# A change to a kernel

A Trainium2 kernel in raw Bass. Each change is traced through the code before it is run; then its result is given, and at the end why.

## The inputs

From the reference program:

~~~python
kernel_name = 'mk_adj_resnorm_d1_adj_r2_10e70f'
_drawn_inputs = setup_inputs
def setup_inputs(seed: int=0):
    np.random.seed(seed)
    _w = jnp.asarray
    def _rec_inputs():
        import jax
        import jax.numpy as jnp
        _gk = jax.random.key(seed)
        x = 7.22e-05 + 1 * jax.random.normal(jax.random.fold_in(_gk, 1), (64, 128, 256), jnp.float32)
        _a = jax.random.bernoulli(jax.random.fold_in(_gk, 2), 0.125, (128, 128))
        _a = jnp.logical_or(_a, jnp.swapaxes(_a, -1, -2))
        _a = jnp.logical_or(_a, jnp.eye(128, dtype=bool))
        _af = _a.astype(jnp.float32)
        _af = _af * jax.random.uniform(jax.random.fold_in(_gk, 3), (128, 128), jnp.float32, 0.05, 0.00390622)
        adj = _af
        return (x, adj)
    x, adj = _rec_inputs()
    def _L0_gnn_setup():
        import jax, jax.numpy as jnp
        import numpy as np
        B, N, D, T = (64, 128, 256, 3)
        def _lin(v, W, b):
            return jnp.einsum('...i,oi->...o', v, W) + b
        key = jax.random.key(seed)
        ks = jax.random.split(key, 12)
        s2 = 1.0 / np.sqrt(2 * D)
        s1 = 1.0 / np.sqrt(D)
        return {'x': jax.random.normal(ks[0], (B, N, D), jnp.float32), 'in_mat': jax.random.uniform(ks[1], (N, N), jnp.float32) / N, 'out_mat': jax.random.uniform(ks[2], (N, N), jnp.float32) / N, 'w3_w': jax.random.normal(ks[3], (D, 2 * D), jnp.float32) * s2, 'w3_b': jnp.zeros((D,), jnp.float32), 'u3_w': jax.random.normal(ks[4], (D, D), jnp.float32) * s1, 'u3_b': jnp.zeros((D,), jnp.float32), 'w4_w': jax.random.normal(ks[5], (D, 2 * D), jnp.float32) * s2, 'w4_b': jnp.zeros((D,), jnp.float32), 'w5_w': jax.random.normal(ks[6], (D, 2 * D), jnp.float32) * s2, 'w5_b': jnp.zeros((D,), jnp.float32), 'u5_w': jax.random.normal(ks[7], (D, D), jnp.float32) * s1, 'u5_b': jnp.zeros((D,), jnp.float32)}
    _L0_gnn_all = _L0_gnn_setup()
    _L0_gnn_in = {k: v for k, v in _L0_gnn_all.items() if k in ('w3_w', 'w3_b', 'u3_w', 'u3_b', 'w4_w', 'w4_b', 'w5_w', 'w5_b', 'u5_w', 'u5_b')}
    del _L0_gnn_all
    return {'x': x, 'adj': adj, 'L0_gnn_w3_w': _L0_gnn_in['w3_w'], 'L0_gnn_w3_b': _L0_gnn_in['w3_b'], 'L0_gnn_u3_w': _L0_gnn_in['u3_w'], 'L0_gnn_u3_b': _L0_gnn_in['u3_b'], 'L0_gnn_w4_w': _L0_gnn_in['w4_w'], 'L0_gnn_w4_b': _L0_gnn_in['w4_b'], 'L0_gnn_w5_w': _L0_gnn_in['w5_w'], 'L0_gnn_w5_b': _L0_gnn_in['w5_b'], 'L0_gnn_u5_w': _L0_gnn_in['u5_w'], 'L0_gnn_u5_b': _L0_gnn_in['u5_b']}
def setup_inputs(seed=0):
    import zlib
    import numpy as np
    out = dict(_drawn_inputs(seed))
    spreads = {'L0_gnn_w3_b': (0.0, 0.442),
     'L0_gnn_u3_b': (0.0, 0.387),
     'L0_gnn_w4_b': (0.0, 0.8),
     'L0_gnn_w5_b': (0.0, 0.1),
     'L0_gnn_u5_b': (0.0, 0.1)}
    factors = {'L0_gnn_w4_w': 3.296}
    for name, (base, spread) in spreads.items():
        noise = np.random.default_rng([zlib.crc32(name.encode()), seed]).standard_normal(out[name].shape)
        drawn = base * np.exp(spread * noise) if base else spread * noise
        out[name] = jnp.asarray(drawn.astype(out[name].dtype))
    for name, factor in factors.items():
        out[name] = (out[name] * factor).astype(out[name].dtype)
    return out
~~~

## The kernel

This version passes the check below. Parts that the changes do not touch are left out, as marked.

~~~python
from contextlib import ExitStack
import concourse.bass as bass
from concourse import mybir
F32 = mybir.dt.float32
F32R = mybir.dt.float32r
# ... lines 6 to 12 stand in the diff
    B, N, D = x.shape
    ROWS = 512
    GB = ROWS // N
    C = D // P
# ... lines 17 to 28 stand in the diff
    ctx = ExitStack()
    with ctx:
        def sb(name, shape, dt=F32):
            return ctx.enter_context(nc.sbuf_tensor(name, shape, dt))
        def ps(name):
            return ctx.enter_context(nc.psum_tensor(name, [P, 2, ROWS], F32))
        def sem(name):
            return ctx.enter_context(nc.semaphore(name))
        ident = sb("ident", [P, P])
        neg_half = sb("neg_half", [P, GB])
        wide = [sb(f"wide{k}", [P, C, 2 * D]) for k in range(3)]
        square = [sb(f"square{k}", [P, C, D]) for k in range(2)]
        wsum = [sb(f"wsum{k}", [P, C, D]) for k in range(3)]
        adj_in = sb("adj_in", [P, N])
        bias_rows = sb("bias_rows", [5 * C, P])
        bias_in = sb("bias_in", [P, 5, C])
        bias = sb("bias", [P, 3, C])
        wt_hi = [sb(f"wt_hi{k}", [P, C, D], F32R) for k in range(5)]
        wt_lo = [sb(f"wt_lo{k}", [P, C, D], F32R) for k in range(5)]
# ... lines 48 to 69 stand in the diff
        rh = sb("rh", [P, C, ROWS])
# ... lines 71 to 77 stand in the diff
            return t[:, :, h * HALF:(h + 1) * HALF]
        def by_chunk(bank):
            return bank.rearrange("p (c r) -> p c r", c=C)
        def by_batch(bank):
            return bank.rearrange("p (b d) -> p b d", b=HB)
        w_loaded = [sem(f"w_loaded{k}") for k in range(5)]
        adj_loaded, bias_loaded = sem("adj_loaded"), sem("bias_loaded")
        ident_zero, ident_ready, neg_half_ready = sem("ident_zero"), sem("ident_ready"), sem("neg_half_ready")
        adjT_ready = sem("adjT_ready")
        wsum_ready, bias_ready = sem("wsum_ready"), sem("bias_ready")
# ... lines 88 to 100 stand in the diff
        neg_mean_ready = [sem(f"neg_mean_ready{q}") for q in range(SLOTS)]
# ... lines 102 to 107 stand in the diff
        a_hi_ready = sem("a_hi_ready")
        a_lo_ready = sem("a_lo_ready")
        u_ready = sem("u_ready")
        u_copied = sem("u_copied")
        rpre_ready = sem("rpre_ready")
        rsum_ready = sem("rsum_ready")
        r_ready = sem("r_ready")
        zpre_ready = sem("zpre_ready")
        z_ready = sem("z_ready")
        rh_ready = sem("rh_ready")
        rh_hi_ready = sem("rh_hi_ready")
        rh_lo_ready = sem("rh_lo_ready")
        vpre_ready = sem("vpre_ready")
        v_ready = sem("v_ready")
# ... lines 122 to 183 stand in the diff
                nc.tensor.matmul(dst, lhs_lo, rhs_hi, start=first, stop=False, skip_group_check=True)
                nc.tensor.matmul(dst, lhs_hi, rhs_lo, start=False, stop=False, skip_group_check=True)
                return nc.tensor.matmul(dst, lhs_hi, rhs_hi, start=False, stop=last, skip_group_check=True)
            def dense(dst, k, oc, hi, lo, start, stop):
                for kc in range(C):
                    cols = slice(oc * P, (oc + 1) * P)
# ... lines 190 to 220 stand in the diff
                pe.wait_ge(hT_hi_ready, C * frames(i, j))
# ... lines 222 to 249 stand in the diff
                    dense(ps_uz, W3, oc, aT_hi, aT_lo, False, True).then_inc(zpre_ready, 1)
# ... lines 251 to 260 stand in the diff
                pe.wait_ge(rh_hi_ready, C * frames(i, j))
                pe.wait_ge(rh_lo_ready, C * frames(i, j))
                for oc in range(C):
                    dense(ps_v, U5, oc, rh_hi, rh_lo, False, True).then_inc(vpre_ready, 1)
            def transpose_weight(k):
                if k in (U3, U5):
                    pe.wait_ge(w_loaded[k], DMA)
                    src = square[k - U3]
                else:
                    pe.wait_ge(wsum_ready, (W4, W3, W5).index(k) + 1)
                    src = wsum[k]
                dst = wt_bank[k].rearrange("p (c o) -> p c o", c=C)
                for kc in range(C):
                    for oc in range(C):
                        done = nc.tensor.transpose(dst[:, kc, oc * P:(oc + 1) * P],
                                                   src[:, oc, kc * P:(kc + 1) * P], ident[:, :])
                done.then_inc(wt_transposed, 1)
# ... lines 278 to 284 stand in the diff
                transpose_weight(U3)
                pe.wait_ge(adjT_ready, 1)
                aggregate(0, 0)
                transpose_weight(W4)
                weight_ready(U3)
                u_product(0, 0)
                pe.wait_ge(bias_loaded, 5 * DMA)
                nc.tensor.transpose(bias_bank, bias_rows[:, :],
                                    ident[0:5 * C, 0:5 * C]).then_inc(bias_transposed, 1)
# ... lines 294 to 300 stand in the diff
                transpose_weight(U5)
# ... lines 302 to 341 stand in the diff
            def h_high(i, j, c):
                if j < SLOTS:
                    act.wait_ge(xT_ready[j], i + 1)
                else:
                    act.wait_ge(h_ready, C * frames(i, j - SLOTS) - 1 + c)
                nc.scalar.copy(hT_hi[:, c, :], h_of(j)[:, c, :]).then_inc(hT_hi_ready, 1)
            def copy_u(i, j):
                for oc in range(C):
                    act.wait_ge(u_ready, C * frames(i, j) - 1 + oc)
                    nc.scalar.copy(u_sb[:, oc, :], ps_uz[:, oc, :]).then_inc(u_copied, 1)
            def tanh_v(i, j):
                for oc in range(C):
                    act.wait_ge(vpre_ready, C * frames(i, j) - 1 + oc)
                    nc.scalar.activation(ps_v[:, oc, :], ps_v[:, oc, :], ACT.Tanh,
# ... lines 356 to 381 stand in the diff
                if following:
                    split_first_half(*following)
            def weight_high(k):
                act.wait_ge(wt_transposed, PREPARED.index(k) + 1)
                nc.scalar.copy(wt_hi[k][:, :, :], wt_bank[k].rearrange("p (c o) -> p c o", c=C))\
                  .then_inc(wt_hi_ready, 1)
            act.dma_start(square[0][:, :, :], u3_w.rearrange("(c p) i -> p c i", p=P)).then_inc(w_loaded[U3], DMA)
            act.dma_start(square[1][:, :, :], u5_w.rearrange("(c p) i -> p c i", p=P)).then_inc(w_loaded[U5], DMA)
            for n, b in enumerate((w3_b, u3_b, w4_b, w5_b, u5_b)):
                act.dma_start(bias_rows[C * n:C * (n + 1), :], b.rearrange("(c p) -> c p", p=P)).then_inc(bias_loaded, DMA)
            act.wait_ge(adj_transposed, 1)
            nc.scalar.copy(adjT[:, :], adj_bank).then_inc(adjT_ready, 1)
            weight_high(U3)
            for c in range(C):
                h_high(0, 0, c)
            for hf in range(2):
                a_high(0, 0, hf)
            weight_high(W4)
            copy_u(0, 0)
            act.wait_ge(bias_transposed, 1)
            nc.scalar.copy(bias_in[:, :, :], bias_bank.rearrange("p (n c) -> p n c", c=C)).then_inc(bias_copied, 1)
            weight_high(W3)
            weight_high(W5)
            weight_high(U5)
# ... lines 406 to 442 stand in the diff
                                        ALU.subtract).then_inc(a_lo_ready, 1)
            def v_minus_h(i, j, c):
                dve.wait_ge(v_ready, C * frames(i, j) - 1 + c)
                nc.vector.tensor_tensor(dz[:, c, :], ps_v[:, c, :], h_of(j)[:, c, :],
# ... lines 447 to 466 stand in the diff
                nc.vector.tensor_tensor(rh_lo[:, c, :], rh[:, c, :], f32(rh_hi[:, c, :]),
                                        ALU.subtract).then_inc(rh_lo_ready, 1)
            def h_low(i, j, c):
# ... lines 470 to 476 stand in the diff
                if before:
                    bi, bj = frame_before(i, j)
                    v_minus_h(bi, bj, 0)
                    times_z(bi, bj, 0)
                    v_minus_h(bi, bj, 1)
                    new_h(bi, bj, 0)
                    times_z(bi, bj, 1)
                add_u(i, j, 0)
                if before:
                    new_h(bi, bj, 1)
                add_u(i, j, 1)
                for c in range(C):
                    if following:
                        h_low(*following, c)
# ... lines 491 to 500 stand in the diff
            def sum_halves(k):
                dve.wait_ge(w_loaded[k], DMA)
                nc.vector.tensor_tensor(wsum[k][:, :, :], wide[k][:, :, 0:D], wide[k][:, :, D:2 * D],
                                        ALU.add).then_inc(wsum_ready, 1)
            def weight_low(k):
                dve.wait_ge(wt_hi_ready, PREPARED.index(k) + 1)
                nc.vector.tensor_tensor(wt_lo[k][:, :, :], wt_bank[k].rearrange("p (c o) -> p c o", c=C),
                                        f32(wt_hi[k][:, :, :]), ALU.subtract).then_inc(wt_lo_ready, 1)
            transpose_x(0, 0)
            weight_low(U3)
            for c in range(C):
                h_low(0, 0, c)
            sum_halves(W4)
            for hf in range(2):
                a_low(0, 0, hf)
            weight_low(W4)
            sum_halves(W3)
            dve.wait_ge(bias_copied, 1)
            for b, (l, r) in ((BZ, (0, 1)), (BR, (2, 1)), (BV, (3, 4))):
                nc.vector.tensor_tensor(bias[:, b, :], bias_in[:, l, :], bias_in[:, r, :],
                                        ALU.add).then_inc(bias_ready, 1)
            weight_low(W3)
            sum_halves(W5)
# ... lines 524 to 586 stand in the diff
    import numpy as np
    import concourse.bacc as bacc
    from concourse.bass_utils import run_bass_kernel_spmd
    nc = bacc.Bacc("TRN2", target_bir_lowering=False, num_devices=1)
    arrays, args = {}, []
# ... lines 592 to 599 left out
~~~

## The check

Each version is built for the chip and then run in the instruction-level simulator with its race detector on. The run must end, and the outputs must be finite and agree with the reference within bounds. A version can fail by a data race, a semaphore race, a deadlock, NaN or inf, wrong values, a read of memory that it has not written, or a refusal by the build. The simulator fills memory that was never written with NaN and refuses most reads of bytes that still belong to an earlier tile.

## Change 1, to the kernel above

~~~diff
--- before.py
+++ after.py
@@ -6,7 +6,7 @@
 ALU = mybir.AluOpType
 ACT = mybir.ActivationFunctionType
 STEPS = 3
-SLOTS = 2
+SLOTS = 4
 P = 128
 EPS = 1e-5
 def build(nc, x, adj, w3_w, w3_b, u3_w, u3_b, w4_w, w4_b, w5_w, w5_b, u5_w, u5_b, out):
@@ -17,12 +17,12 @@
     HB = GB // 2
     HALF = ROWS // 2
     FR = STEPS * SLOTS
-    PAIRS = B // (GB * SLOTS)
+    ROUNDS = B // (GB * SLOTS)
     BLK = 32
     QUADS = P // BLK
     NBLK = ROWS // BLK
     DMA = 16
-    assert N == P and C == 2 and GB == 4 and PAIRS * GB * SLOTS == B
+    assert N == P and C == 2 and GB == 4 and ROUNDS * GB * SLOTS == B
     x_rows = x.rearrange("b n d -> n b d")
     x_blocks = x.rearrange("b n d -> (b n) d").rearrange("(k r) (c q f) -> q r c k f", r=BLK, c=C, f=BLK)
     out_rows = out.rearrange("b n d -> n b d")
@@ -48,22 +48,22 @@
         adjT = sb("adjT", [P, N])
         W3, W4, W5, U3, U5 = range(5)
         BZ, BR, BV = range(3)
-        x_in = [sb(f"x_in{q}", [P, GB, D]) for q in range(SLOTS)]
-        x_blk = [sb(f"x_blk{q}", [P, C, NBLK, BLK]) for q in range(SLOTS)]
         xT = [sb(f"xT{q}", [P, C, ROWS]) for q in range(SLOTS)]
-        x_res = [sb(f"x_res{q}", [P, GB, D]) for q in range(SLOTS)]
-        y = [sb(f"y{q}", [P, GB, D]) for q in range(SLOTS)]
         hT = [sb(f"hT{q}", [P, C, ROWS]) for q in range(SLOTS)]
-        z = [sb(f"z{q}", [P, C, ROWS]) for q in range(SLOTS)]
+        hn = [sb(f"hn{q}", [P, C, GB, P]) for q in range(SLOTS)]
         stats = [sb(f"stats{q}", [P, GB, 6]) for q in range(SLOTS)]
         meanvar = [sb(f"meanvar{q}", [P, GB, 2]) for q in range(SLOTS)]
         var_eps = [sb(f"var_eps{q}", [P, GB]) for q in range(SLOTS)]
         neg_mean = [sb(f"neg_mean{q}", [P, GB]) for q in range(SLOTS)]
         rstd = [sb(f"rstd{q}", [P, GB]) for q in range(SLOTS)]
         shift = [sb(f"shift{q}", [P, GB]) for q in range(SLOTS)]
+        x_in = [sb(f"x_in{k}", [P, GB, D]) for k in range(2)]
+        x_blk = [sb(f"x_blk{k}", [P, C, NBLK, BLK]) for k in range(2)]
+        hb = [sb(f"hb{k}", [P, C, GB, QUADS, BLK]) for k in range(2)]
+        z = [sb(f"z{k}", [P, C, ROWS]) for k in range(2)]
+        y = [sb(f"y{k}", [P, GB, D]) for k in range(2)]
         hT_hi = sb("hT_hi", [P, C, ROWS], F32R)
         hT_lo = sb("hT_lo", [P, C, ROWS], F32R)
-        hn = sb("hn", [P, GB, D])
         aT_hi = sb("aT_hi", [P, C, ROWS], F32R)
         aT_lo = sb("aT_lo", [P, C, ROWS], F32R)
         u_sb = sb("u_sb", [P, C, ROWS])
@@ -71,7 +71,7 @@
         rh_hi = sb("rh_hi", [P, C, ROWS], F32R)
         rh_lo = sb("rh_lo", [P, C, ROWS], F32R)
         dz = sb("dz", [P, C, ROWS])
-        ps_v, ps_uz, ps_a, ps_tr = ps("ps_v"), ps("ps_uz"), ps("ps_a"), ps("ps_tr")
+        ps_v, ps_uz, ps_a, ps_r = ps("ps_v"), ps("ps_uz"), ps("ps_a"), ps("ps_r")
         def f32(t):
             return t.bitcast(F32)
         def half(t, h):
@@ -88,13 +88,12 @@
         bias_transposed, bias_copied = sem("bias_transposed"), sem("bias_copied")
         adj_transposed = sem("adj_transposed")
         wt_transposed, wt_hi_ready, wt_lo_ready = sem("wt_transposed"), sem("wt_hi_ready"), sem("wt_lo_ready")
-        x_loaded = [sem(f"x_loaded{q}") for q in range(SLOTS)]
-        stored = [sem(f"stored{q}") for q in range(SLOTS)]
-        blocks_loaded = [sem(f"blocks_loaded{q}") for q in range(SLOTS)]
+        x_loaded = [sem(f"x_loaded{k}") for k in range(2)]
+        blocks_loaded = [sem(f"blocks_loaded{k}") for k in range(2)]
+        stored = [sem(f"stored{k}") for k in range(2)]
         xT_ready = [sem(f"xT_ready{q}") for q in range(SLOTS)]
-        x_kept = [sem(f"x_kept{q}") for q in range(SLOTS)]
-        h_out = [sem(f"h_out{q}") for q in range(SLOTS)]
-        y_ready = [sem(f"y_ready{q}") for q in range(SLOTS)]
+        xh_ready = [sem(f"xh_ready{q}") for q in range(SLOTS)]
+        moved = [sem(f"moved{q}") for q in range(SLOTS)]
         stats_ready = [sem(f"stats_ready{q}") for q in range(SLOTS)]
         meanvar_ready = [sem(f"meanvar_ready{q}") for q in range(SLOTS)]
         var_eps_ready = [sem(f"var_eps_ready{q}") for q in range(SLOTS)]
@@ -102,6 +101,8 @@
         rstd_ready = [sem(f"rstd_ready{q}") for q in range(SLOTS)]
         shift_ready = [sem(f"shift_ready{q}") for q in range(SLOTS)]
         normed = [sem(f"normed{q}") for q in range(SLOTS)]
+        hb_ready = sem("hb_ready")
+        y_transposed = sem("y_transposed")
         hT_hi_ready = sem("hT_hi_ready")
         hT_lo_ready = sem("hT_lo_ready")
         a_ready = sem("a_ready")
@@ -122,62 +123,88 @@
         d_ready = sem("d_ready")
         zd_ready = sem("zd_ready")
         h_ready = sem("h_ready")
-        h_transposed = sem("h_transposed")
-        hn_ready = sem("hn_ready")
-        LATER = FR - SLOTS
         pool_passed, dve_passed = sem("pool_passed"), sem("dve_passed")
         def frames(i, j):
             return FR * i + (j + 1)
-        def later(i, j):
-            return LATER * i + (j + 1 - SLOTS)
+        def moves(i, j):
+            return QUADS ** 2 * DMA * (STEPS * i + j // SLOTS + 1)
+        def turn(i, q):
+            return SLOTS // 2 * i + (q // 2 + 1)
         def frame_before(i, j):
             return (i, j - 1) if j > 0 else (i - 1, FR - 1)
         def h_of(j):
             return xT[j] if j < SLOTS else hT[j % SLOTS]
         PREPARED = (U3, W4, W3, W5, U5)
-        wt_bank = {U3: ps_tr[:, 0, :], W4: ps_v[:, 0, :], W3: ps_v[:, 1, :], W5: ps_a[:, 0, :], U5: ps_a[:, 1, :]}
-        adj_bank = ps_tr[:, 1, 0:N]
-        bias_bank = ps_tr[:, 1, N:N + 5 * C]
+        wt_bank = {U3: ps_r[:, 0, :], W4: ps_v[:, 0, :], W3: ps_v[:, 1, :], W5: ps_a[:, 0, :], U5: ps_a[:, 1, :]}
+        adj_bank = ps_r[:, 1, 0:N]
+        bias_bank = ps_r[:, 1, N:N + 5 * C]
         block = ctx.enter_context(nc.Block())
         @block.sync
         def _(sp):
             def load_blocks(i, q):
                 for f in range(QUADS):
-                    sp.dma_start(x_blk[q][f * BLK:(f + 1) * BLK, :, :, :],
+                    sp.dma_start(x_blk[q % 2][f * BLK:(f + 1) * BLK, :, :, :],
                                  x_blocks[f, :, :, bass.ds((SLOTS * i + q) * NBLK, NBLK), :])\
-                      .then_inc(blocks_loaded[q], DMA)
+                      .then_inc(blocks_loaded[q % 2], DMA)
+            def load_rows(i, q):
+                sp.dma_start(x_in[q % 2][:, :, :],
+                             x_rows[:, bass.ds((SLOTS * i + q) * GB, GB), :]).then_inc(x_loaded[q % 2], DMA)
+            def load(i, q):
+                oi, oq = (i, q - 2) if q >= 2 else (i - 1, q + 2)
+                sp.wait_ge(xT_ready[oq], oi + 1)
+                load_blocks(i, q)
+                sp.wait_ge(a_ready, 2 * frames(oi, oq))
+                load_rows(i, q)
+            def move(i, j):
+                sp.wait_ge(hb_ready, frames(i, j))
+                for n in range(QUADS):
+                    for f in range(QUADS):
+                        sp.dma_start(hn[j % SLOTS][n * BLK:(n + 1) * BLK, :, :, f * BLK:(f + 1) * BLK],
+                                     hb[j % 2][f * BLK:(f + 1) * BLK, :, :, n, :]).then_inc(moved[j % SLOTS], DMA)
+            def store(i, q):
+                sp.wait_ge(normed[q], GB * (i + 1))
+                sp.dma_start(out_rows[:, bass.ds((SLOTS * i + q) * GB, GB), :],
+                             y[q % 2][:, :, :]).then_inc(stored[q % 2], DMA)
+            def frame(i, j, carry):
+                if j < 2:
+                    load(i, j + 2)
+                if carry and 1 <= j <= SLOTS:
+                    store(i - 1, j - 1)
+                if carry or j > 0:
+                    move(*frame_before(i, j))
+            for k in range(2):
+                sp.sem_inc(stored[k], DMA)
             wide_in = [w3_w, w4_w, w5_w]
             sp.dma_start(adj_in[:, :], adj).then_inc(adj_loaded, DMA)
             load_blocks(0, 0)
-            sp.dma_start(x_in[0][:, :, :], x_rows[:, 0:GB, :]).then_inc(x_loaded[0], DMA)
+            load_rows(0, 0)
             for k in (W4, W3, W5):
                 sp.dma_start(wide[k][:, :, :],
                              wide_in[k].rearrange("(c p) i -> p c i", p=P)).then_inc(w_loaded[k], DMA)
             load_blocks(0, 1)
-            sp.dma_start(x_in[1][:, :, :], x_rows[:, GB:2 * GB, :]).then_inc(x_loaded[1], DMA)
-            def store(i, q):
-                sp.wait_ge(normed[q], GB * (i + 1))
-                sp.dma_start(out_rows[:, bass.ds((SLOTS * i + q) * GB, GB), :],
-                             y[q][:, :, :]).then_inc(stored[q], DMA)
-            def load(i, q):
-                sp.wait_ge(xT_ready[q], i)
-                load_blocks(i, q)
-                sp.wait_ge(x_kept[q], i)
-                sp.wait_ge(a_ready, 2 * frames(i - 1, q))
-                sp.dma_start(x_in[q][:, :, :],
-                             x_rows[:, bass.ds((SLOTS * i + q) * GB, GB), :]).then_inc(x_loaded[q], DMA)
-            load(1, 0)
-            load(1, 1)
-            with sp.Fori(1, PAIRS - 1) as i:
-                store(i - 1, 0)
-                load(i + 1, 0)
-                store(i - 1, 1)
-                load(i + 1, 1)
-            for i in (PAIRS - 2, PAIRS - 1):
-                store(i, 0)
-                store(i, 1)
-            for q in range(SLOTS):
-                sp.wait_ge(stored[q], DMA * PAIRS)
+            load_rows(0, 1)
+            EARLY = SLOTS + 1
+            for j in range(EARLY):
+                frame(0, j, False)
+            with sp.Fori(1, ROUNDS) as i:
+                load(i, 0)
+                load(i, 1)
+                for j in range(EARLY, FR):
+                    frame(i - 1, j, True)
+                for j in range(EARLY):
+                    frame(i, j, True)
+            last = ROUNDS - 1
+            for j in range(EARLY, FR):
+                frame(last, j, True)
+            for q in range(SLOTS - 1):
+                store(last, q)
+            for hf in range(2):
+                part = slice(hf * HB, (hf + 1) * HB)
+                sp.wait_ge(normed[SLOTS - 1], GB * last + HB * (hf + 1))
+                sp.dma_start(out_rows[:, B - GB + hf * HB:B - GB + (hf + 1) * HB, :],
+                             y[1][:, part, :]).then_inc(stored[1], DMA)
+            sp.wait_ge(stored[0], DMA * (SLOTS // 2 * ROUNDS + 1))
+            sp.wait_ge(stored[1], DMA * (SLOTS // 2 * ROUNDS + 2))
         @block.tensor
         def _(pe):
             def product(dst, lhs_hi, lhs_lo, rhs_hi, rhs_lo, first, last):
@@ -190,31 +217,19 @@
                     done = product(dst[:, oc, :], wt_hi[k][:, kc, cols], wt_lo[k][:, kc, cols],
                                    hi[:, kc, :], lo[:, kc, :], start and kc == 0, stop and kc == C - 1)
                 return done
-            def transpose_h(q, signal):
-                for b in range(GB):
-                    bank = by_batch(ps_tr[:, b // HB, :])
-                    for c in range(C):
-                        done = nc.tensor.transpose(bank[:, b % HB, c * P:(c + 1) * P],
-                                                   hT[q][:, c, b * N:(b + 1) * N], ident[:, :])
-                    if b % HB == HB - 1:
-                        done.then_inc(signal, 1)
-            def last_h(i, q, before):
-                pe.wait_ge(h_ready, C * frames(i, FR - SLOTS + q))
-                pe.wait_ge(rh_ready, C * before)
-                transpose_h(q, h_out[q])
             def aggregate(i, j):
-                src = x_in[j] if j < SLOTS else hn
+                q = j % SLOTS
                 if j < SLOTS:
-                    pe.wait_ge(x_loaded[j], DMA * (i + 1))
+                    pe.wait_ge(x_loaded[q % 2], DMA * turn(i, q))
+                else:
+                    pe.wait_ge(moved[q], moves(i, j - SLOTS))
                 for hf in range(2):
-                    if j >= SLOTS:
-                        pe.wait_ge(hn_ready, 2 * later(i, j) - 1 + hf)
                     bank = by_chunk(ps_a[:, hf, :])
                     for bb in range(HB):
                         b = hf * HB + bb
                         for c in range(C):
-                            feats = slice(c * P, (c + 1) * P)
-                            done = nc.tensor.matmul(bank[:, c, bb * N:(bb + 1) * N], src[:, b, feats],
+                            h_nodes = x_in[q % 2][:, b, c * P:(c + 1) * P] if j < SLOTS else hn[q][:, c, b, :]
+                            done = nc.tensor.matmul(bank[:, c, bb * N:(bb + 1) * N], h_nodes,
                                                     adjT[:, :], start=True, stop=True)
                     done.then_inc(a_ready, 1)
             def u_product(i, j):
@@ -222,28 +237,15 @@
                 pe.wait_ge(hT_lo_ready, C * frames(i, j))
                 for oc in range(C):
                     dense(ps_uz, U3, oc, hT_hi, hT_lo, True, True).then_inc(u_ready, 1)
-            def first_half(i, j, carry):
-                if j < SLOTS:
-                    if carry:
-                        last_h(i - 1, j, frames(i, j - 1))
-                    aggregate(i, j)
-                    if carry or j > 0:
-                        pe.wait_ge(z_ready, C * frames(i, j - 1))
-                    u_product(i, j)
-                else:
-                    pe.wait_ge(h_ready, C * frames(i, j - SLOTS))
-                    pe.wait_ge(rh_ready, C * frames(i, j - 1))
-                    transpose_h(j % SLOTS, h_transposed)
-                    pe.wait_ge(z_ready, C * frames(i, j - 1))
-                    u_product(i, j)
-                    aggregate(i, j)
-            def gate_r(i, j, carry):
+            def first_half(i, j):
+                aggregate(i, j)
+                pe.wait_ge(z_ready, C * frames(*frame_before(i, j)))
+                u_product(i, j)
+            def gate_r(i, j):
                 pe.wait_ge(a_hi_ready, 2 * frames(i, j))
                 pe.wait_ge(a_lo_ready, 2 * frames(i, j))
-                if j < SLOTS and carry:
-                    pe.wait_ge(y_ready[j], 2 * i)
-                for oc in range(C):
-                    dense(ps_tr, W4, oc, aT_hi, aT_lo, True, True).then_inc(rpre_ready, 1)
+                for oc in range(C):
+                    dense(ps_r, W4, oc, aT_hi, aT_lo, True, True).then_inc(rpre_ready, 1)
             def gate_z(i, j):
                 for oc in range(C):
                     pe.wait_ge(u_copied, C * frames(i, j) - 1 + oc)
@@ -251,10 +253,10 @@
             def value(i, j, carry):
                 for oc in range(C):
                     if carry or j > 0:
-                        pe.wait_ge(d_ready, C * frames(i, j - 1) - 1 + oc)
+                        pe.wait_ge(d_ready, C * frames(*frame_before(i, j)) - 1 + oc)
                     dense(ps_v, W5, oc, aT_hi, aT_lo, True, False)
             def second_half(i, j, carry):
-                gate_r(i, j, carry)
+                gate_r(i, j)
                 gate_z(i, j)
                 value(i, j, carry)
             def candidate(i, j):
@@ -278,7 +280,7 @@
             def weight_ready(k):
                 pe.wait_ge(wt_hi_ready, PREPARED.index(k) + 1)
                 pe.wait_ge(wt_lo_ready, PREPARED.index(k) + 1)
-            def first_pair():
+            def first_round():
                 pe.wait_ge(ident_ready, 1)
                 pe.wait_ge(adj_loaded, DMA)
                 nc.tensor.transpose(adj_bank, adj_in[:, :], ident[:, :]).then_inc(adj_transposed, 1)
@@ -294,7 +296,7 @@
                 transpose_weight(W3)
                 weight_ready(W4)
                 pe.wait_ge(bias_copied, 1)
-                gate_r(0, 0, False)
+                gate_r(0, 0)
                 transpose_weight(W5)
                 weight_ready(W3)
                 gate_z(0, 0)
@@ -302,40 +304,47 @@
                 weight_ready(W5)
                 value(0, 0, False)
                 weight_ready(U5)
-                first_half(0, 1, False)
+                first_half(0, 1)
                 candidate(0, 0)
                 for j in range(1, FR):
                     second_half(0, j, False)
                     if j < FR - 1:
-                        first_half(0, j + 1, False)
+                        first_half(0, j + 1)
                         candidate(0, j)
-            first_pair()
-            with pe.Fori(1, PAIRS) as i:
-                first_half(i, 0, True)
+            first_round()
+            with pe.Fori(1, ROUNDS) as i:
+                first_half(i, 0)
                 candidate(i - 1, FR - 1)
                 for j in range(FR):
                     second_half(i, j, True)
                     if j < FR - 1:
-                        first_half(i, j + 1, True)
+                        first_half(i, j + 1)
                         candidate(i, j)
-            last = PAIRS - 1
-            last_h(last, 0, frames(last, FR - 1))
-            candidate(last, FR - 1)
-            pe.wait_ge(y_ready[0], 2 * PAIRS)
-            last_h(last, 1, frames(last, FR - 1))
+            last = ROUNDS - 1
+            pe.wait_ge(rh_hi_ready, C * frames(last, FR - 1))
+            pe.wait_ge(rh_lo_ready, C * frames(last, FR - 1))
+            for hf in range(2):
+                for oc in range(C):
+                    cols = slice(oc * P, (oc + 1) * P)
+                    for kc in range(C):
+                        done = product(half(ps_v, hf)[:, oc, :], wt_hi[U5][:, kc, cols], wt_lo[U5][:, kc, cols],
+                                       half(rh_hi, hf)[:, kc, :], half(rh_lo, hf)[:, kc, :], False, kc == C - 1)
+                done.then_inc(vpre_ready, 1)
+            for hf in range(2):
+                pe.wait_ge(h_ready, C * frames(last, FR - 1) - 1 + hf)
+                bank = by_batch(ps_r[:, hf, :])
+                for bb in range(HB):
+                    b = hf * HB + bb
+                    for c in range(C):
+                        done = nc.tensor.transpose(bank[:, bb, c * P:(c + 1) * P],
+                                                   hT[SLOTS - 1][:, c, b * N:(b + 1) * N], ident[:, :])
+                done.then_inc(y_transposed, 1)
         @block.scalar
         def _(act):
             def split_first_half(i, j):
-                if j >= SLOTS:
-                    for hf in range(2):
-                        act.wait_ge(h_transposed, 2 * later(i, j) - 1 + hf)
-                        nc.scalar.copy(hn[:, hf * HB:(hf + 1) * HB, :],
-                                       by_batch(ps_tr[:, hf, :])).then_inc(hn_ready, 1)
-                    copy_u(i, j)
                 for hf in range(2):
                     a_high(i, j, hf)
-                if j < SLOTS:
-                    copy_u(i, j)
+                copy_u(i, j)
             def a_high(i, j, hf):
                 act.wait_ge(a_ready, 2 * frames(i, j) - 1 + hf)
                 nc.scalar.copy(half(aT_hi, hf), by_chunk(ps_a[:, hf, :])).then_inc(a_hi_ready, 1)
@@ -356,26 +365,27 @@
                                          bias=bias[:, BV, oc:oc + 1]).then_inc(v_ready, 1)
             def normalise(i, q):
                 act.wait_ge(shift_ready[q], i + 1)
+                act.wait_ge(stored[q % 2], DMA * turn(i, q))
                 for b in range(GB):
-                    nc.scalar.activation(y[q][:, b, :], y[q][:, b, :], ACT.Identity, bias=shift[q][:, b:b + 1],
+                    nc.scalar.activation(y[q % 2][:, b, :].rearrange("p (c f) -> p c f", c=C),
+                                         hn[q][:, :, b, :], ACT.Identity, bias=shift[q][:, b:b + 1],
                                          scale=rstd[q][:, b:b + 1]).then_inc(normed[q], 1)
             def frame(i, j, carry, following):
-                q = j % SLOTS
                 if carry or j > 0:
                     tanh_v(*frame_before(i, j))
-                if carry and j in (SLOTS, SLOTS + 1):
-                    normalise(i - 1, j - SLOTS)
+                if carry and j < SLOTS:
+                    normalise(i - 1, j)
                 for oc in range(C):
                     if following:
                         h_high(*following, oc)
                     act.wait_ge(rsum_ready, C * frames(i, j) - 1 + oc)
-                    nc.scalar.activation(ps_tr[:, oc, :], ps_tr[:, oc, :], ACT.Sigmoid,
+                    nc.scalar.activation(ps_r[:, oc, :], ps_r[:, oc, :], ACT.Sigmoid,
                                          bias=bias[:, BR, oc:oc + 1]).then_inc(r_ready, 1)
                 for oc in range(C):
                     act.wait_ge(zpre_ready, C * frames(i, j) - 1 + oc)
-                    if (carry or j >= SLOTS) and oc == 0:
-                        act.wait_ge(zd_ready, C * frames(i, j - SLOTS))
-                    nc.scalar.activation(z[q][:, oc, :], ps_uz[:, oc, :], ACT.Sigmoid,
+                    if (carry or j >= 2) and oc == 0:
+                        act.wait_ge(zd_ready, C * frames(i, j - 2))
+                    nc.scalar.activation(z[j % 2][:, oc, :], ps_uz[:, oc, :], ACT.Sigmoid,
                                          bias=bias[:, BZ, oc:oc + 1]).then_inc(z_ready, 1)
                     act.wait_ge(rh_ready, C * frames(i, j) - 1 + oc)
                     nc.scalar.copy(rh_hi[:, oc, :], rh[:, oc, :]).then_inc(rh_hi_ready, 1)
@@ -406,37 +416,48 @@
             act.wait_ge(bias_ready, 3)
             for j in range(FR - 1):
                 frame(0, j, False, (0, j + 1))
-            with act.Fori(1, PAIRS) as i:
+            with act.Fori(1, ROUNDS) as i:
                 frame(i - 1, FR - 1, False, (i, 0))
                 for j in range(FR - 1):
                     frame(i, j, True, (i, j + 1))
-            frame(PAIRS - 1, FR - 1, False, None)
-            tanh_v(PAIRS - 1, FR - 1)
-            for q in range(SLOTS):
-                normalise(PAIRS - 1, q)
+            last = ROUNDS - 1
+            frame(last, FR - 1, False, None)
+            normalise(last, 0)
+            for hf in range(2):
+                act.wait_ge(vpre_ready, C * frames(last, FR - 1) - 1 + hf)
+                for oc in range(C):
+                    v = half(ps_v, hf)[:, oc, :]
+                    nc.scalar.activation(v, v, ACT.Tanh, bias=bias[:, BV, oc:oc + 1]).then_inc(v_ready, 1)
+            normalise(last, 1)
+            normalise(last, 2)
+            q = SLOTS - 1
+            act.wait_ge(stored[1], DMA * turn(last, q))
+            for hf in range(2):
+                act.wait_ge(shift_ready[q], last + 1 + hf)
+                for b in range(hf * HB, (hf + 1) * HB):
+                    nc.scalar.activation(y[1][:, b, :], by_batch(ps_r[:, hf, :])[:, b % HB, :], ACT.Identity,
+                                         bias=shift[q][:, b:b + 1], scale=rstd[q][:, b:b + 1]).then_inc(normed[q], 1)
         @block.vector
         def _(dve):
-            def residual(i, q, carry):
-                dve.wait_ge(x_kept[q], i + 1)
-                if carry:
-                    dve.wait_ge(stored[q], DMA * i)
-                for hf in range(2):
-                    dve.wait_ge(h_out[q], 2 * i + hf + 1)
-                    part = slice(hf * HB, (hf + 1) * HB)
-                    nc.vector.tensor_tensor(y[q][:, part, :], by_batch(ps_tr[:, hf, :]), x_res[q][:, part, :],
-                                            ALU.add).then_inc(y_ready[q], 1)
             def statistics(i, q):
-                dve.wait_ge(y_ready[q], 2 * (i + 1))
+                dve.wait_ge(moved[q], moves(i, FR - SLOTS + q))
                 for b in range(GB):
-                    nc.vector.bn_stats(stats[q][:, b, :], y[q][:, b, :]).then_inc(stats_ready[q], 1)
+                    nc.vector.bn_stats(stats[q][:, b, :], hn[q][:, :, b, :]).then_inc(stats_ready[q], 1)
                 dve.wait_ge(stats_ready[q], GB * (i + 1))
                 dve.sem_inc(dve_passed, 1)
                 for b in range(GB):
                     nc.vector.bn_aggr(meanvar[q][:, b, :], stats[q][:, b, :]).then_inc(meanvar_ready[q], 1)
             def transpose_x(i, q):
-                dve.wait_ge(blocks_loaded[q], QUADS * DMA * (i + 1))
+                dve.wait_ge(blocks_loaded[q % 2], QUADS * DMA * turn(i, q))
                 nc.vector.transpose(xT[q][:, :, :].rearrange("p c r -> p (c r)"),
-                                    x_blk[q][:, :, :, :].rearrange("p c k f -> p (c k f)")).then_inc(xT_ready[q], 1)
+                                    x_blk[q % 2][:, :, :, :].rearrange("p c k f -> p (c k f)")).then_inc(xT_ready[q], 1)
+            def transpose_blocks(i, j, again):
+                dve.wait_ge(h_ready, C * frames(i, j))
+                if again:
+                    bi, bj = (i, j - 2) if j >= 2 else (i - 1, j - 2 + FR)
+                    dve.wait_ge(moved[bj % SLOTS], moves(bi, bj))
+                nc.vector.transpose(hb[j % 2][:, :, :, :, :].rearrange("p c b n f -> p (c b n f)"),
+                                    hT[j % SLOTS][:, :, :].rearrange("p c r -> p (c r)")).then_inc(hb_ready, 1)
             def a_low(i, j, hf):
                 dve.wait_ge(a_hi_ready, 2 * frames(i, j) - 1 + hf)
                 nc.vector.tensor_tensor(half(aT_lo, hf), by_chunk(ps_a[:, hf, :]), f32(half(aT_hi, hf)),
@@ -447,20 +468,24 @@
                                         ALU.subtract).then_inc(d_ready, 1)
             def times_z(i, j, c):
                 dve.wait_ge(d_ready, C * frames(i, j) - 1 + c)
-                nc.vector.tensor_tensor(dz[:, c, :], dz[:, c, :], z[j % SLOTS][:, c, :],
+                nc.vector.tensor_tensor(dz[:, c, :], dz[:, c, :], z[j % 2][:, c, :],
                                         ALU.mult).then_inc(zd_ready, 1)
             def new_h(i, j, c):
                 dve.wait_ge(zd_ready, C * frames(i, j) - 1 + c)
-                nc.vector.tensor_tensor(hT[j % SLOTS][:, c, :], dz[:, c, :], h_of(j)[:, c, :],
+                base = h_of(j)
+                if j >= FR - SLOTS:
+                    base = xT[j % SLOTS]
+                    dve.wait_ge(xh_ready[j % SLOTS], i + 1)
+                nc.vector.tensor_tensor(hT[j % SLOTS][:, c, :], dz[:, c, :], base[:, c, :],
                                         ALU.add).then_inc(h_ready, 1)
             def add_u(i, j, c):
                 dve.wait_ge(rpre_ready, C * frames(i, j) - 1 + c)
                 dve.wait_ge(u_copied, C * frames(i, j) - 1 + c)
-                nc.vector.tensor_tensor(ps_tr[:, c, :], ps_tr[:, c, :], u_sb[:, c, :],
+                nc.vector.tensor_tensor(ps_r[:, c, :], ps_r[:, c, :], u_sb[:, c, :],
                                         ALU.add).then_inc(rsum_ready, 1)
             def times_r(i, j, c):
                 dve.wait_ge(r_ready, C * frames(i, j) - 1 + c)
-                nc.vector.tensor_tensor(rh[:, c, :], ps_tr[:, c, :], h_of(j)[:, c, :],
+                nc.vector.tensor_tensor(rh[:, c, :], ps_r[:, c, :], h_of(j)[:, c, :],
                                         ALU.mult).then_inc(rh_ready, 1)
             def rh_low(i, j, c):
                 dve.wait_ge(rh_hi_ready, C * frames(i, j) - 1 + c)
@@ -470,7 +495,7 @@
                 dve.wait_ge(hT_hi_ready, C * frames(i, j) - 1 + c)
                 nc.vector.tensor_tensor(hT_lo[:, c, :], h_of(j)[:, c, :], f32(hT_hi[:, c, :]),
                                         ALU.subtract).then_inc(hT_lo_ready, 1)
-            def frame(i, j, carry, following, output, output_carry):
+            def frame(i, j, carry, following):
                 before = carry or j > 0
                 if following and following[1] < SLOTS:
                     transpose_x(*following)
@@ -491,10 +516,12 @@
                     times_r(i, j, c)
                 rh_low(i, j, 0)
                 rh_low(i, j, 1)
-                if carry and j in (1, 2):
-                    statistics(i - 1, j - 1)
-                if output:
-                    residual(*output, output_carry)
+                if before:
+                    transpose_blocks(bi, bj, carry or bj >= 2)
+                if j == FR - 1:
+                    statistics(i, 0)
+                elif carry and j < SLOTS - 1:
+                    statistics(i - 1, j + 1)
                 if following:
                     for hf in range(2):
                         a_low(*following, hf)
@@ -524,63 +551,71 @@
             weight_low(W5)
             weight_low(U5)
             for j in range(FR - 1):
-                frame(0, j, False, (0, j + 1), None, False)
-            with dve.Fori(1, PAIRS) as i:
-                frame(i - 1, FR - 1, False, (i, 0), (i - 1, 0), True)
+                frame(0, j, False, (0, j + 1))
+            with dve.Fori(1, ROUNDS) as i:
+                frame(i - 1, FR - 1, True, (i, 0))
                 for j in range(FR - 1):
-                    frame(i, j, True, (i, j + 1), (i - 1, 1) if j == 0 else None, True)
-            frame(PAIRS - 1, FR - 1, False, None, None, False)
-            last = PAIRS - 1
-            residual(last, 0, True)
-            v_minus_h(last, FR - 1, 0)
-            times_z(last, FR - 1, 0)
-            v_minus_h(last, FR - 1, 1)
-            new_h(last, FR - 1, 0)
-            times_z(last, FR - 1, 1)
-            new_h(last, FR - 1, 1)
-            statistics(last, 0)
-            residual(last, 1, True)
+                    frame(i, j, True, (i, j + 1))
+            last = ROUNDS - 1
+            frame(last, FR - 1, True, None)
             statistics(last, 1)
+            q = SLOTS - 1
+            dve.wait_ge(xh_ready[q], ROUNDS)
+            for hf in range(2):
+                dve.wait_ge(v_ready, C * frames(last, FR - 2) + C * (hf + 1))
+                nc.vector.tensor_tensor(half(dz, hf), half(ps_v, hf), half(hT[q], hf), ALU.subtract).then_inc(d_ready, 1)
+                dve.wait_ge(d_ready, C * frames(last, FR - 1) - 1 + hf)
+                nc.vector.tensor_tensor(half(dz, hf), half(dz, hf), half(z[1], hf), ALU.mult).then_inc(zd_ready, 1)
+                dve.wait_ge(zd_ready, C * frames(last, FR - 1) - 1 + hf)
+                nc.vector.tensor_tensor(half(hT[q], hf), half(dz, hf), half(xT[q], hf), ALU.add).then_inc(h_ready, 1)
+            statistics(last, 2)
+            for hf in range(2):
+                dve.wait_ge(y_transposed, hf + 1)
+                for b in range(hf * HB, (hf + 1) * HB):
+                    nc.vector.bn_stats(stats[q][:, b, :],
+                                       by_batch(ps_r[:, hf, :])[:, b % HB, :]).then_inc(stats_ready[q], 1)
+                dve.wait_ge(stats_ready[q], GB * last + HB * (hf + 1))
+                for b in range(hf * HB, (hf + 1) * HB):
+                    nc.vector.bn_aggr(meanvar[q][:, b, :], stats[q][:, b, :]).then_inc(meanvar_ready[q], 1)
         @block.gpsimd
         def _(pool):
-            def keep_x(i, q, carry):
-                pool.wait_ge(x_loaded[q], DMA * (i + 1))
-                if carry:
-                    pool.wait_ge(y_ready[q], 2 * i)
-                if carry:
+            def add_x(i, q):
+                pool.wait_ge(h_ready, C * frames(i, FR - 2 * SLOTS + q))
+                nc.gpsimd.tensor_tensor(xT[q][:, :, :], xT[q][:, :, :], hT[q][:, :, :],
+                                        ALU.add).then_inc(xh_ready[q], 1)
+            def scale_and_shift(i, q, part=slice(0, GB), nth=1, in_loop=True):
+                pool.wait_ge(meanvar_ready[q], GB * i + part.stop)
+                if in_loop:
                     pool.sem_inc(pool_passed, 1)
-                nc.gpsimd.tensor_copy(x_res[q][:, :, :], x_in[q][:, :, :]).then_inc(x_kept[q], 1)
-            def scale_and_shift(i, q):
-                pool.wait_ge(meanvar_ready[q], GB * (i + 1))
-                pool.sem_inc(pool_passed, 1)
-                nc.gpsimd.tensor_scalar(var_eps[q][:, :], meanvar[q][:, :, 1], EPS, None,
+                nc.gpsimd.tensor_scalar(var_eps[q][:, part], meanvar[q][:, part, 1], EPS, None,
                                         ALU.add).then_inc(var_eps_ready[q], 1)
-                nc.gpsimd.tensor_scalar(neg_mean[q][:, :], meanvar[q][:, :, 0], -1.0, None,
+                nc.gpsimd.tensor_scalar(neg_mean[q][:, part], meanvar[q][:, part, 0], -1.0, None,
                                         ALU.mult).then_inc(neg_mean_ready[q], 1)
-                pool.wait_ge(var_eps_ready[q], i + 1)
-                nc.gpsimd.tensor_tensor(rstd[q][:, :], var_eps[q][:, :], neg_half[:, :],
+                pool.wait_ge(var_eps_ready[q], i + nth)
+                nc.gpsimd.tensor_tensor(rstd[q][:, part], var_eps[q][:, part], neg_half[:, part],
                                         ALU.pow).then_inc(rstd_ready[q], 1)
-                pool.wait_ge(rstd_ready[q], i + 1)
-                pool.wait_ge(neg_mean_ready[q], i + 1)
-                nc.gpsimd.tensor_tensor(shift[q][:, :], neg_mean[q][:, :], rstd[q][:, :],
+                pool.wait_ge(rstd_ready[q], i + nth)
+                pool.wait_ge(neg_mean_ready[q], i + nth)
+                nc.gpsimd.tensor_tensor(shift[q][:, part], neg_mean[q][:, part], rstd[q][:, part],
                                         ALU.mult).then_inc(shift_ready[q], 1)
-            def pair(i, carry):
-                for q in range(SLOTS):
-                    if carry:
-                        scale_and_shift(i - 1, q)
-                for q in range(SLOTS):
-                    keep_x(i, q, carry)
             nc.gpsimd.memset(ident[:, :], 0.0).then_inc(ident_zero, 1)
             pool.wait_ge(ident_zero, 1)
             nc.gpsimd.affine_select(out=ident[:, :], in_=ident[:, :], compare_op=ALU.not_equal, fill=1.0,
                                     base=0, pattern=[[-1, P]], channel_multiplier=1).then_inc(ident_ready, 1)
             nc.gpsimd.memset(neg_half[:, :], -0.5).then_inc(neg_half_ready, 1)
             pool.wait_ge(neg_half_ready, 1)
-            pair(0, False)
-            with pool.Fori(1, PAIRS) as i:
-                pair(i, True)
-            scale_and_shift(PAIRS - 1, 0)
-            scale_and_shift(PAIRS - 1, 1)
+            for q in range(SLOTS):
+                add_x(0, q)
+            with pool.Fori(1, ROUNDS) as i:
+                for q in range(SLOTS):
+                    scale_and_shift(i - 1, q)
+                for q in range(SLOTS):
+                    add_x(i, q)
+            last = ROUNDS - 1
+            for q in range(SLOTS - 1):
+                scale_and_shift(last, q, in_loop=False)
+            for hf in range(2):
+                scale_and_shift(last, SLOTS - 1, slice(hf * HB, (hf + 1) * HB), hf + 1, in_loop=False)
 _INS = ["x", "adj", "L0_gnn_w3_w", "L0_gnn_w3_b", "L0_gnn_u3_w", "L0_gnn_u3_b", "L0_gnn_w4_w", "L0_gnn_w4_b",
         "L0_gnn_w5_w", "L0_gnn_w5_b", "L0_gnn_u5_w", "L0_gnn_u5_b"]
 def kernel(**inputs):
~~~

### Trace

1. Hunks in order.
- `SLOTS` 2→4: FR=12, `ROUNDS`=64/16=4.
- SBUF: `x_res` gone; `hn` per slot [P,C,GB,P]; `x_in`, `x_blk`, `z`, `y` and new `hb` two deep.
- `ps_tr` renamed `ps_r`.
- Semaphores: new `xh_ready`, `moved`, `hb_ready`, `y_transposed`; helpers `moves`, `turn`.
- SP: `load`, `move` (16 SBUF→SBUF DMAs), `store`, pre-increment of `stored`.
- PE: `transpose_h` gone, `aggregate` reads `hn[q]`, tail split by halves.
- ACT: `normalise` reads `hn`, waits `stored`; new tail.
- DVE: `residual` gone, `transpose_blocks` added, `bn_stats` on `hn`, `new_h` uses `xT`.
- Pool: `add_x`, sliced `scale_and_shift`.

2. SBUF. A 1024-float tile is 4 KiB a partition: xT 4, hT 4, hn 4, five pairs 10, nine singles: 31 tiles, 124 KiB. Weights: wide 12, square 4, wsum 6, wt_hi/lo 20, 42 KiB. With small tiles about 169 KiB, far below the 208 KiB the Trainium skill, "SBUF — State Buffer", gives as usable.

3. `stored[k]`. The line `sp.sem_inc(stored[k], DMA)` raises it from the sequencer to 16, and then `store` DMAs increment it. The Trainium skill, "DMA: Bandwidth & Descriptors", says a DMA semaphore is to be dedicated and must be 0 at its first DMA use. Here it is 16 at first use. The counts agree: `normalise(0,0)` waits 16·turn(0,0)=16, met by the pre-increment; `normalise(0,2)` waits 32, after store(0,0). Can store(0,2) share the count with store(0,0)? It waits `normed[2]`, which follows the wait for 32, so one of the two is in flight. End: stored[0]=16+8·16=144=16·9; stored[1]=16+7·16+2·16=160=16·10, both match. The stated rule is broken; who enforces it, the Trainium skill does not say.

4. SP order. Round 0: frame 0 loads (0,2) after `xT_ready[0]`≥1 and `a_ready`≥2; frame 1 loads (0,3) after `a_ready`≥4, then move(0,0); moves 1 to 3 follow in frames 2 to 4. aggregate(0,1) and aggregate(0,3) need only loads, so no cycle. In the loop, load(1,0) waits `xT_ready[2]`≥1 and `a_ready`≥6; load(1,1) waits `a_ready`≥8, reached by aggregate(0,3) without any move. Then frames 5..11 of round i−1 move 4..10, and frame(i,0) moves (i−1,11). load(i,2) precedes that move and needs aggregate(i,0), which needs only load(i,0). store(i−1,0) in frame 1 needs normalise in ACT frame(i,0), fed by move(i−1,8), already issued. store(i−1,3) needs move(i−1,11), issued at frame 0. No wait stands in front of its own producer.

5. `moved[q]`. Each move adds 256; `moves(i,j)`=256·(3i+j//4+1). aggregate(0,4) waits 256; statistics(0,0) waits moves(0,8)=768. A second move on the same q needs `hb_ready` of frame j+4, which follows aggregate(j+4), which waited the full count. Across rounds, move(i,q) follows transpose_blocks(i,q), placed on DVE after statistics(i−1,q) waited its count. Waits land on whole moves.

6. Layout. `hT` is [feature, c, b·128+node]; 32×32 block transpose gives hb[f·32+node%32, c, b, n, feature%32]. The DMA puts that in hn[n·32+node%32, c, b, f·32+feature%32]. So `hn[q][:, c, b, :]` is [node, feature], as `x_in` was. Correct stationary operand.

7. Overwrite of `hb` and `hn`. `hb[j%2]` is guarded by `moved[bj % SLOTS]` for frame j−2; `again` is false only for bj 0,1 of round 0. move(i,8+q) overwrites hn read by aggregate(i,8+q), which precedes h of that frame. move(i,0) overwrites `hn[0]` read by `normalise(i-1,0)`: transpose_blocks(i,0) waits `h_ready`(i,0), behind v_minus_h, behind `v_ready` from tanh_v(i,0) in ACT frame(i,1), issued after normalise in ACT frame(i,0) on the FIFO queue. For q=3, normalise sits in frame 3, tanh_v(i,3) in frame 4. Chained through later ACT increments.

8. `add_x`. It waits `h_ready` for frame 4+q, then updates `xT[q]`. Earlier readers of `xT[q]` belong to frame q; h(4+q) depends on all of them by data (h_high via u, times_r via rh). new_h(8+q) waits `xh_ready`, reads `xT[q]`=x+h, writes `hT[q]`, so Pool's read of `hT[q]` is finished. Result dz+x+h is the residual sum. transpose_x(i+1,q) runs in DVE frame(i,11) or later, after new_h(i,8+q): for q=0 frame 9; for q=3, transpose_x in frame(i+1,2), new_h(i,11) in frame(i+1,0). Closed.

9. Pool against ACT. Pool runs four scale_and_shift(i−1,·) then add_x(i,·). statistics(i−1,3) is in DVE frame(i,2), needing move(i−1,11); normalise(i−1,3) is in ACT frame(i,3). DVE frame(i,2) needs ACT frame 2 only. normalise(i−1,1) in ACT frame(i,1) needs statistics in DVE frame(i,0), after rh_low(i,0), fed by ACT frame 0. No cycle.

10. `bn_stats` input. `hn[q][:, :, b, :]` is [128,2,128] with a step of 512 between chunks, the output `stats[q][:, b, :]` six values. The passing call took a flat [128,256]. Whether a two-chunk input yields six values or six per chunk, the Trainium skill does not say. Open; the printed lines do not settle it.

11. `gate_r` lost `y_ready` and, with transpose_h, the `rh_ready` wait. It overwrites `ps_r` read by times_r(j−1). It waits `a_lo_ready`(j), raised by a_low, issued on DVE after times_r(j−1) and rh_low, which itself waited on `rh_hi_ready`. Ordered. `first_half` now waits `z_ready` always; for (i,0) frames(i−1,11). aggregate(j+1) overwrites `ps_a` after gate_r(j) waited `a_lo_ready`(j).

12. Tail. `half(ps_v, hf)[:, oc, :]` is bank oc, columns hf·256 onward, all 128 partitions. PE writes hf=0 in banks 0 and 1, increments `vpre_ready` to 95, and goes on to hf=1 in the same banks with no wait. ACT waits C·48−1+0=95 and runs Tanh in place on bank 0, columns 0..255, while PE accumulates into bank 0, columns 256..511. The Trainium skill, "PSUM — Partial Sum Buffer", states that two engines in one bank × quadrant collide even on disjoint columns. Nothing orders these. Likewise DVE waits `v_ready`≥94+2=96 and reads half 0 of both banks while ACT's hf=1 Tanh works in the same banks. A bank conflict present on the printed lines.

13. Rest of tail. Counts: `v_ready` ends 98, `h_ready` 95/96 by half, `shift_ready[3]` 4 then 5 with nth 1,2, `normed[3]` 14,16. `ps_r` transposes use bank hf; DVE stats then ACT through `shift_ready`, separate banks per half. Accumulate bits in `ps_v` were set by `value`, with `start` False here. Consistent.

14. Weighing. Steps 3 and 10 are build-time or early questions that the printed lines leave undecided. Semaphore counts, layouts and SBUF reuse close. The unordered sharing of `ps_v` banks in step 12, PE against ACT and ACT against DVE, is established by the code and lacks any guarding wait. The forecast is a PSUM bank conflict in the final frame.

Verdict before the run: it fails with a data race (chance of passing: 42 in 100).

### Result

The version failed with a data race.

~~~text
PsumBankConflict: PSUM bank conflict (core 0): Activation READ(ps_v) and the earlier PE WRITE(ps_v) both use PSUM bank 0, partitions 0-31, and nothing orders them: the earlier instruction is PE instruction #3292 and engine Activation is only synchronized with PE instructions through #3286.
Prior Instruction I-2785 :  PE Matmult out=[dt.float32@ps_v_set+256:[[1024, 128], [1, 256]]] in=[dt.float32r@rh_hi_set+768:[[1024, 128], [1, 256]], dt.float32r@wt_hi4_set+256:[[512, 128], [1, 128]]] start_tensor_calc=False stop_tensor_calc=True tile_size=(128, 128) tile_position=(0, 0) 
Current Instruction I-3666 : ACT Activation wait:S[vpre_ready]>=95 out=[dt.float32@ps_v_set:[[1024, 128], [1, 256]]] in=[dt.float32@ps_v_set:[[1024, 128], [1, 256]], dt.float32@bias_set+4:[[6, 128], [1, 1]], 1, 0] func=ActivationFunctionType.Tanh  update:S[v_ready]++1
~~~

## Trying a fix

Step 12 found this fault: PE #3292 writes ps_v+256, the second half in bank 0, while Tanh waits only for vpre_ready 95, reached at #3286. A repair can order PE before ACT, and ACT before DVE; full counts 96 and 98 do both.

~~~diff
--- before.py
+++ after.py
@@ -425,5 +425,5 @@
             normalise(last, 0)
             for hf in range(2):
-                act.wait_ge(vpre_ready, C * frames(last, FR - 1) - 1 + hf)
+                act.wait_ge(vpre_ready, C * frames(last, FR - 1))
                 for oc in range(C):
                     v = half(ps_v, hf)[:, oc, :]
@@ -563,5 +563,5 @@
             dve.wait_ge(xh_ready[q], ROUNDS)
             for hf in range(2):
-                dve.wait_ge(v_ready, C * frames(last, FR - 2) + C * (hf + 1))
+                dve.wait_ge(v_ready, C * frames(last, FR - 2) + 2 * C)
                 nc.vector.tensor_tensor(half(dz, hf), half(ps_v, hf), half(hT[q], hf), ALU.subtract).then_inc(d_ready, 1)
                 dve.wait_ge(d_ready, C * frames(last, FR - 1) - 1 + hf)
~~~

ACT enters `ps_v` after both PE halves, at 96, and DVE after all four Tanh increments, at 94+4=98. Neither PE nor ACT waits on the tail's DVE work before producing those counts, so no cycle arises. The `ps_r` tail keeps one bank per half. No space is added. The remaining risk is a fault hidden later in the tail, in the half-sized statistics or the last stores, or wrong values. Chance of passing: 85 in 100.

The patched version passed the check.

The pass confirms the two full counts for the build and the simulator; the patched version was not run on a chip. The patch cures the conflict but gives up overlap on `ps_v`: ACT's first half waits for all of PE's product, and DVE's first half for all four Tanh calls. Half-sized work on `dz`, `hT` and `ps_r` remains. The DVE line was not tested alone, so the run does not prove its need.

## Why change 1 failed

The rule comes from the Trainium skill, "PSUM — Partial Sum Buffer": two engines must not use one bank × quadrant at once, even on disjoint columns. Here each `oc` is one 2 KiB bank.

Before the change the tail used `candidate(last, FR - 1)` and `tanh_v`, which signal and wait per `oc`, after a whole bank is written, and `v_minus_h` waits per bank too.

By that page a chip is harmed when the accesses overlap: `PSUM_COLLISION`, status 1004, and mostly wrong reads (not run).

The trace in hindsight. Step 12 decided it, and it holds.

The patched version's pass settles both open doubts for the build and the simulator. The `sp.sem_inc(stored[k], DMA)` line of step 3 and the two-chunk `bn_stats` input of step 10 were accepted, and the patched version keeps both. The skill's rule that a DMA semaphore starts at 0 still stands against that line; on a chip this is not run.

Step 7 rested on ACT's FIFO queue to order the `normalise` read before a later increment. The ACT-against-DVE conflict of step 12 follows from the code, but no run shows it.

To carry over. When a change pipelines a PSUM tile in pieces between engines, map each piece to its bank, and check that each of the producer's accesses to that bank × quadrant either comes before the increment that releases the piece or waits until the consumer has finished with it. A column split inside a bank does not separate two engines.
